# A change to a kernel

A Trainium2 kernel in Tile for eight cores. Each change is traced through the code before it is run; then its result is given, and at the end why.

## The inputs

From the reference program:

~~~python
kernel_name = 'mk_prb_d1_jaxref_r4_14a4fa'
~~~

The reference program's inputs, by name, type and shape, before any split over the cores:

~~~text
L0_attn_x: bfloat16 [1, 4096, 256]
L0_attn_in_proj_w: bfloat16 [1024, 256]
L0_attn_conv_w: bfloat16 [512, 1, 4]
L0_attn_conv_b: bfloat16 [512]
L0_attn_x_proj_w: bfloat16 [544, 512]
L0_attn_dt_proj_w: bfloat16 [512, 512]
L0_attn_dt_proj_b: bfloat16 [512]
L0_attn_A_log: bfloat16 [512, 16]
L0_attn_D: bfloat16 [512]
L0_attn_out_proj_w: bfloat16 [256, 512]
L0_ffn_gate_w: bfloat16 [256, 8]
L0_ffn_w1: bfloat16 [8, 256, 1024]
L0_ffn_w2: bfloat16 [8, 1024, 256]
~~~

## The kernel

This version passes the check below. Lines that stand in the diff are not repeated here, as marked.

~~~python
import concourse.bass as bass
import concourse.tile as tile
from concourse import mybir
from concourse.expressions import smax
BF = mybir.dt.bfloat16
F32 = mybir.dt.float32
ALU = mybir.AluOpType
ACT = mybir.ActivationFunctionType
GROUPS = [list(range(8))]
NCH = 4
# ... lines 11 to 16 stand in the diff
    nc = tc.nc
    x = ins["L0_attn_x"]
    w_in = ins["L0_attn_in_proj_w"]
    w_conv = ins["L0_attn_conv_w"]
    b_conv = ins["L0_attn_conv_b"]
    w_xp = ins["L0_attn_x_proj_w"]
    w_dt = ins["L0_attn_dt_proj_w"]
    b_dt = ins["L0_attn_dt_proj_b"]
    a_log = ins["L0_attn_A_log"]
    d_vec = ins["L0_attn_D"]
    w_out = ins["L0_attn_out_proj_w"]
    w_gate = ins["L0_ffn_gate_w"]
    w1 = ins["L0_ffn_w1"]
    w2 = ins["L0_ffn_w2"]
    out = outs[0]
    pid = nc.partition_id()
    bc_dram = [nc.dram_tensor(f"bc_dram{j}", [32, CT], BF) for j in range(NCH)]
    with (
        tc.sbuf_pool(name="const", bufs=1) as cp,
# ... lines 36 to 168 stand in the diff
        xact = cp.tile([128, 4, NCH, 128], BF, name="xact")
        zs = cp.tile([128, 4, NCH, 128], BF, name="zs")
# ... lines 171 to 205 stand in the diff
            with tc.collective(replica_groups=GROUPS, shared_outs=[rx[:], bc_dram[j][:, :]], sems=2) as cc:
                n = cc.remote_dma_broadcast_einops(bc_dram[j][:, :], bcs[j][:], remote_sem=cc.sems[0],
                                                   repeat="R s t -> S s (R t)")
                cc.wait_inc(cc.sems[0], n, acquire=[bc_dram[j][:, :]])
                n = 0
                for c in range(2):
                    n += cc.remote_dma_broadcast_einops(
# ... lines 213 to 335 stand in the diff
        def stage_c(j):
            gt = wp.tile([128, 4, 128], BF, name="gt", bufs=2)
            nc.vector.tensor_tensor(out=gt[:], in0=y_rx[j][:], in1=zs[:, :, j, :], op=ALU.mult)
            nc.vector.tensor_tensor(out=gt[:], in0=gt[:], in1=dxz[:, :, j, :], op=ALU.add)
# ... lines 340 to 396 stand in the diff
~~~

## The check

Each version is built for the chip and then run in the instruction-level simulator with its race detector on. The run must end, and the outputs must be finite and agree with the reference within bounds. A version can fail by a data race, a semaphore race, a deadlock, NaN or inf, wrong values, a read of memory that it has not written, or a refusal by the build. The simulator fills memory that was never written with NaN and refuses most reads of bytes that still belong to an earlier tile. Tile gives a tile its slot at its first write; tiles of one tag take their slots in the order in which the code first writes them, while other ready work may be reordered; a deadlock over slots is found when the kernel is built. The race detector takes semaphore waits and drains, with what follows from them, as order. Queue order serves between TensorE's matmuls and transposes, except in the row-tile case below; on another engine it does not order a compute instruction's write after an earlier compute instruction's read, whatever the distance. It also counts as data races, when nothing orders them, two engines on one PSUM bank and 32-partition quadrant, reads included; two matmuls from different row tiles of one tiling mode into one bank and quadrant; and two Pool instructions in which different Q7 cores both read or both write the same 16 partitions, the cores being counted from each operand's start partition. A wait on an engine's compute instruction covers its earlier compute instructions. Most reads of SBUF or PSUM bytes last written under another tensor's name are refused, padding included.

## Change 1, to the kernel above

~~~diff
--- before.py
+++ after.py
@@ -11,6 +11,7 @@
 CT = 1024
 NPAIR = 8
 NE = 8
+NWARM = 10
 def input_shard_spec():
     return {}
 def kernel(tc, ins, outs):
@@ -36,133 +37,40 @@
         tc.sbuf_pool(name="work", bufs=2) as wp,
         tc.psum_pool(name="psum", bufs=2) as pp,
     ):
-        def pa(shape, dt=F32):
-            return pp.tile(shape, dt, tag="pa", bufs=3, name="pa")
         xt = cp.tile([128, NCH, 256], BF, name="xt")
         xh = cp.tile([12, 256], BF, name="xh")
-        nc.sync.dma_start(out=xt[:, 0, :], in_=x[0, bass.ds(pid * 128, 128), :])
-        nc.sync.dma_start(out=xh[0:3, :], in_=x[0, bass.ds(smax(pid * 128 - 3, 0), 3), :])
-        for j in range(1, NCH):
-            nc.sync.dma_start(out=xh[3 * j:3 * j + 3, :], in_=x[0, bass.ds(pid * 128 + (CT * j - 3), 3), :])
         win_n = wp.tile([128, 8, 256], BF, name="win_n", bufs=1)
-        wiv = w_in[:, :].rearrange("(a p) k -> p a k", p=128)
-        nc.sync.dma_start(out=win_n[:, 0:4, :], in_=wiv[:, 0:4, :])
         cw = cp.tile([128, 4, 4], BF, name="cw")
         cb = cp.tile([128, 4], BF, name="cb")
         dtb = cp.tile([128, 4], BF, name="dtb")
         dv = cp.tile([128, 4], BF, name="dv")
-        nc.sync.dma_start(out=cw[:], in_=w_conv[:, 0, :].rearrange("(a p) k -> p a k", p=128))
         wnat = wp.tile([128, 2, 4, 512], BF, name="wnat", tag="hT", bufs=2)
         wxp_n = wnat[:, 0]
         wdt_n = wnat[:, 1]
         wxb_n = wp.tile([32, 512], BF, name="wxb_n", bufs=1)
-        nc.sync.dma_start(out=wdt_n, in_=w_dt[:, :].rearrange("(a p) k -> p a k", p=128))
-        nc.sync.dma_start(out=wxp_n, in_=w_xp[0:512, :].rearrange("(a p) k -> p a k", p=128))
-        nc.sync.dma_start(out=wxb_n[:], in_=w_xp[512:544, :])
-        nc.sync.dma_start(out=cb[:], in_=b_conv[:].rearrange("(a p) -> p a", p=128))
-        nc.sync.dma_start(out=dtb[:], in_=b_dt[:].rearrange("(a p) -> p a", p=128))
         al = cp.tile([128, 8], BF, name="al")
-        for c in range(2):
-            for a in range(4):
-                nc.sync.dma_start(
-                    out=al[64 * c + 16 * a:64 * c + 16 * a + 16, :],
-                    in_=a_log[bass.ds(pid * 16 + 128 * a, 16), 8 * c:8 * c + 8],
-                )
-        for j in range(1, NCH):
-            nc.sync.dma_start(out=xt[:, j, :], in_=x[0, bass.ds(pid * 128 + CT * j, 128), :])
-        nc.sync.dma_start(out=win_n[:, 4:8, :], in_=wiv[:, 4:8, :])
-        nc.sync.dma_start(out=dv[:], in_=d_vec[:].rearrange("(a p) -> p a", p=128))
         gw = cp.tile([128, 2, NE], BF, name="gw")
-        nc.sync.dma_start(out=gw[:], in_=w_gate[:, :].rearrange("(k p) e -> p k e", p=128))
         wout_n = wp.tile([128, 2, 512], BF, name="wout_n", bufs=1)
-        nc.sync.dma_start(out=wout_n[:], in_=w_out[:, :].rearrange("(a p) k -> p a k", p=128))
         ident = cp.tile([128, 128], BF, name="ident")
-        ones = cp.tile([128, 128], BF, name="ones")
-        nc.vector.memset(ones[:], 1.0)
-        nc.gpsimd.affine_select(out=ident[:], in_=ones[:], pattern=[[-1, 128]], compare_op=ALU.is_equal,
-                                fill=0.0, base=0, channel_multiplier=1)
+        ones = cp.tile([128, 512], BF, name="ones")
         sel = cp.tile([128, 2, 128], BF, name="sel")
-        nc.gpsimd.memset(sel[:], 0.0)
-        for h in range(2):
-            for c in range(2):
-                nc.gpsimd.tensor_copy(sel[64 * c:64 * c + 64, h, 64 * h:64 * h + 64],
-                                      ident[64 * c:64 * c + 64, 64 * c:64 * c + 64])
         hm = cp.tile([12, 8], F32, name="hm")
-        nc.gpsimd.memset(hm[:], 1.0)
-        nc.gpsimd.memset(hm[0:3, 0:1], 0.0)
         mhalf = cp.tile([128, 1], F32, name="mhalf")
-        nc.vector.memset(mhalf[:], -0.5)
         mv = cp.tile([128, NCH, 2], F32, name="mv")
         rstd = cp.tile([128, NCH], F32, name="rstd")
         xn = cp.tile([128, NCH, 256], BF, name="xn")
         xhn = cp.tile([12, 256], BF, name="xhn")
-        def layernorm(src, m_v, r_s, dst, P, mask=None):
-            st = wp.tile([128, 6], F32, name="st", bufs=3)
-            nc.vector.bn_stats(out=st[0:P, :], in_=src)
-            nc.vector.bn_aggr(out=m_v, in_=st[0:P, :])
-            nc.vector.tensor_scalar_add(st[0:P, 0:1], m_v[:, 1:2], 1e-5)
-            nc.gpsimd.tensor_tensor(out=r_s, in0=st[0:P, 0:1], in1=mhalf[0:P, :], op=ALU.pow)
-            if mask is not None:
-                nc.vector.tensor_tensor(out=r_s, in0=r_s, in1=mask, op=ALU.mult)
-            nc.vector.tensor_scalar(out=dst, in0=src, scalar1=m_v[:, 0:1], scalar2=r_s, op0=ALU.subtract, op1=ALU.mult)
         hmv = cp.tile([12, 2], F32, name="hmv")
         hrs = cp.tile([12, 1], F32, name="hrs")
-        layernorm(xt[:, 0, :], mv[:, 0, :], rstd[:, 0:1], xn[:, 0, :], 128)
-        layernorm(xh[:], hmv[:], hrs[:], xhn[:], 12, mask=hm[:, bass.ds(pid, 1)])
         xnT = cp.tile([128, 2, NCH, 131], BF, name="xnT")
-        def transpose_to(dst, src_list, rows=128, eng=None):
-            n = len(src_list)
-            ps = pp.tile([128, n, 128], BF, tag="pa", bufs=3, name="pt")
-            for i, s in enumerate(src_list):
-                nc.tensor.transpose(ps[:, i, 0:rows], s, ident[0:rows, 0:rows])
-            if eng == "act":
-                nc.scalar.copy(out=dst, in_=ps[:, :, 0:rows])
-            else:
-                nc.vector.tensor_copy(dst, ps[:, :, 0:rows])
         winT = cp.tile([128, 2, 1024], BF, name="winT")
-        for k in range(2):
-            transpose_to(winT[:, k, 0:512].rearrange("p (a q) -> p a q", a=4),
-                         [win_n[:, a, 128 * k:128 * k + 128] for a in range(4)], eng="act" if k else None)
-        transpose_to(xnT[:, :, 0, 3:131], [xn[:, 0, 128 * k:128 * k + 128] for k in range(2)])
-        hps = pp.tile([128, 2, 12], BF, tag="pa", bufs=3, name="hps")
-        for k in range(2):
-            nc.tensor.transpose(hps[:, k, :], xhn[:, 128 * k:128 * k + 128], ident[0:12, 0:12])
-        for k in range(2):
-            nc.vector.tensor_copy(xnT[:, k, :, 0:3], hps[:, k, :].rearrange("p (j t) -> p j t", j=NCH))
-        cwf = cp.tile([128, 4, 4], F32, name="cwf")
-        nc.vector.tensor_copy(cwf[:], cw[:])
-        cbf = cp.tile([128, 4], F32, name="cbf")
-        nc.vector.tensor_copy(cbf[:], cb[:])
-        dtbf = cp.tile([128, 4], F32, name="dtbf")
-        nc.vector.tensor_copy(dtbf[:], dtb[:])
-        dvf = cp.tile([128, 4], F32, name="dvf")
-        nc.vector.tensor_copy(dvf[:], dv[:])
         dcw = cp.tile([128, 4, 4, 128], BF, name="dcw")
         dcb = cp.tile([128, 4, 128], BF, name="dcb")
         ddt = cp.tile([128, 4, 128], BF, name="ddt")
-        for a in range(4):
-            for k in range(4):
-                nc.vector.tensor_scalar_mul(dcw[:, a, k, :], ident[:], cwf[:, a, k:k + 1])
-            nc.vector.tensor_scalar_mul(dcb[:, a, :], ident[:], cbf[:, a:a + 1])
-            nc.vector.tensor_scalar_mul(ddt[:, a, :], ident[:], dtbf[:, a:a + 1])
+        dvf = cp.tile([128, 4], F32, name="dvf")
         wdtT = cp.tile([128, 4, 512], BF, name="wdtT")
         wxbT = cp.tile([128, 4, 128], BF, name="wxbT")
         wcT = cp.tile([128, 4, 512], BF, name="wcT")
-        def prep_dt():
-            nc.gpsimd.memset(wxbT[:], 0.0)
-            for k in range(4):
-                transpose_to(wdtT[:, k, :].rearrange("p (a q) -> p a q", a=4),
-                             [wdt_n[:, a, 128 * k:128 * k + 128] for a in range(4)], eng="act" if k % 2 else None)
-            transpose_to(wxbT[:, :, 0:32], [wxb_n[:, 128 * k:128 * k + 128] for k in range(4)], rows=32)
-            for m in range(4):
-                ps = pa([128, 512])
-                for e in range(4):
-                    nc.tensor.matmul(ps[:], lhsT=wxp_n[:, e, 128 * m:128 * m + 128], rhs=wdtT[:, e, :],
-                                     start=(e == 0), stop=(e == 3))
-                if m % 2:
-                    nc.scalar.copy(out=wcT[:, m, :], in_=ps[:])
-                else:
-                    nc.vector.tensor_copy(wcT[:, m, :], ps[:])
         afl = cp.tile([128, 8], F32, name="afl")
         nega = cp.tile([128, 8], F32, name="nega")
         xin = cp.tile([128, 4, NCH, 131], BF, name="xin")
@@ -171,35 +79,160 @@
         tx = [cp.tile([128, 4, 2, 128], BF, name=f"tx{j}") for j in range(NCH)]
         bcs = [cp.tile([32, 128], BF, name=f"bcs{j}") for j in range(NCH)]
         rxs = [None] * NCH
-        def stage_a1(j):
+        xT = cp.tile([128, 2, NCH, 128], BF, name="xT")
+        comb = cp.tile([128, NCH, NE], F32, name="comb")
+        acc = cp.tile([128, NCH, 256], F32, name="acc")
+        woutT = cp.tile([128, 4, 256], BF, name="woutT")
+        dxz = cp.tile([128, 4, NCH, 128], BF, name="dxz")
+        wts = {}
+        hts = {}
+        ats = {}
+        bcb = {}
+        vs = {}
+        gs_ = {}
+        hprev = [None] * NPAIR
+        yps = [None] * NCH
+        y_rx = [None] * NCH
+        def copy(eng, out, in_):
+            if eng == "act":
+                nc.scalar.copy(out=out, in_=in_)
+            else:
+                nc.vector.tensor_copy(out, in_)
+        def h1(shape, dt=F32):
+            return pp.tile(shape, dt, tag="h1", bufs=2, name="h1")
+        def o2(shape, dt=F32):
+            return pp.tile(shape, dt, tag="o2", bufs=2, name="o2")
+        def pa(shape, dt=F32):
+            return pp.tile(shape, dt, tag="pa", bufs=1, name="pa")
+        def loads():
+            wiv = w_in[:, :].rearrange("(a p) k -> p a k", p=128)
+            nc.scalar.dma_start(out=win_n[:, 0:4, :], in_=wiv[:, 0:4, :])
+            nc.sync.dma_start(out=xt[:, 0, :], in_=x[0, bass.ds(pid * 128, 128), :])
+            nc.sync.dma_start(out=xh[0:3, :], in_=x[0, bass.ds(smax(pid * 128 - 3, 0), 3), :])
+            nc.scalar.dma_start(out=wdt_n, in_=w_dt[:, :].rearrange("(a p) k -> p a k", p=128))
+            for j in range(1, NCH):
+                nc.sync.dma_start(out=xh[3 * j:3 * j + 3, :], in_=x[0, bass.ds(pid * 128 + (CT * j - 3), 3), :])
+            nc.scalar.dma_start(out=wxp_n, in_=w_xp[0:512, :].rearrange("(a p) k -> p a k", p=128))
+            nc.sync.dma_start(out=cw[:], in_=w_conv[:, 0, :].rearrange("(a p) k -> p a k", p=128))
+            nc.sync.dma_start(out=cb[:], in_=b_conv[:].rearrange("(a p) -> p a", p=128))
+            nc.sync.dma_start(out=wxb_n[:], in_=w_xp[512:544, :])
+            nc.sync.dma_start(out=dtb[:], in_=b_dt[:].rearrange("(a p) -> p a", p=128))
+            av = a_log[:, :].rearrange("(a t) s -> a t s", a=4)
+            for c in range(2):
+                for a in range(4):
+                    nc.sync.dma_start(out=al[64 * c + 16 * a:64 * c + 16 * a + 16, :],
+                                      in_=a_log[bass.ds(pid * 16 + 128 * a, 16), 8 * c:8 * c + 8])
+            nc.sync.dma_start(out=xt[:, 1:4, :],
+                              in_=x[0, :, :].rearrange("(j t) d -> t j d", j=4)[bass.ds(pid * 128, 128), 1:4, :])
+            nc.sync.dma_start(out=win_n[:, 4:8, :], in_=wiv[:, 4:8, :])
+            nc.sync.dma_start(out=gw[:], in_=w_gate[:, :].rearrange("(k p) e -> p k e", p=128))
+            nc.sync.dma_start(out=dv[:], in_=d_vec[:].rearrange("(a p) -> p a", p=128))
+            nc.sync.dma_start(out=wout_n[:], in_=w_out[:, :].rearrange("(a p) k -> p a k", p=128))
+        def load_w1(e):
+            a1 = wp.tile([128, 2, 1024], BF, name="w1s", bufs=2)
+            nc.sync.dma_start(out=a1[:], in_=w1[e, :, :].rearrange("(k p) f -> p k f", p=128))
+            wts[1, e] = a1
+        def load_w2(e):
+            a2 = wp.tile([128, 8, 256], BF, name="w2s", bufs=2)
+            nc.sync.dma_start(out=a2[:], in_=w2[e, :, :].rearrange("(f p) d -> p f d", p=128))
+            wts[2, e] = a2
+        def constants():
+            nc.vector.memset(ones[:], 1.0)
+            nc.vector.memset(mhalf[:], -0.5)
+            nc.gpsimd.affine_select(out=ident[:], in_=ones[:, 0:128], pattern=[[-1, 128]], compare_op=ALU.is_equal,
+                                    fill=0.0, base=0, channel_multiplier=1)
+            nc.gpsimd.memset(hm[:], 1.0)
+            nc.gpsimd.memset(hm[0:3, 0:1], 0.0)
+            wps = pa([128, 512])
+            for _ in range(NWARM):
+                nc.tensor.matmul(wps[:], lhsT=ones[:, 0:128], rhs=ones[:], start=True, stop=True)
+        def constants2():
+            nc.gpsimd.memset(wxbT[:], 0.0)
+            nc.gpsimd.memset(sel[:], 0.0)
             for h in range(2):
-                ps = pa([128, 2, 131])
+                for c in range(2):
+                    nc.gpsimd.tensor_copy(sel[64 * c:64 * c + 64, h, 64 * h:64 * h + 64],
+                                          ident[64 * c:64 * c + 64, 64 * c:64 * c + 64])
+        def ln_a(src, m_v, r_s, P):
+            st = wp.tile([128, 6], F32, name="st", bufs=5)
+            nc.vector.bn_stats(out=st[0:P, :], in_=src)
+            nc.vector.bn_aggr(out=m_v, in_=st[0:P, :])
+            nc.vector.tensor_scalar_add(st[0:P, 0:1], m_v[:, 1:2], 1e-5)
+            nc.gpsimd.tensor_tensor(out=r_s, in0=st[0:P, 0:1], in1=mhalf[0:P, :], op=ALU.pow)
+        def ln_b(src, m_v, r_s, dst, mask=None):
+            if mask is not None:
+                nc.vector.tensor_tensor(out=r_s, in0=r_s, in1=mask, op=ALU.mult)
+            nc.vector.tensor_scalar(out=dst, in0=src, scalar1=m_v[:, 0:1], scalar2=r_s, op0=ALU.subtract, op1=ALU.mult)
+        def lna(j):
+            ln_a(xt[:, j, :], mv[:, j, :], rstd[:, j:j + 1], 128)
+        def lnb(j):
+            ln_b(xt[:, j, :], mv[:, j, :], rstd[:, j:j + 1], xn[:, j, :])
+        def transpose_to(dst, src_list, pool, rows=128, eng="dve"):
+            n = len(src_list)
+            ps = pool([128, n, 128], BF)
+            for i, s in enumerate(src_list):
+                nc.tensor.transpose(ps[:, i, 0:rows], s, ident[0:rows, 0:rows])
+            copy(eng, dst, ps[:, :, 0:rows])
+        def win_T(k, half, pool, eng):
+            transpose_to(winT[:, k, 512 * half:512 * half + 512].rearrange("p (a q) -> p a q", a=4),
+                         [win_n[:, 4 * half + a, 128 * k:128 * k + 128] for a in range(4)], pool, eng=eng)
+        def xn_T(j, pool, eng):
+            transpose_to(xnT[:, :, j, 3:131], [xn[:, j, 128 * k:128 * k + 128] for k in range(2)], pool, eng=eng)
+        def halo_T(pool):
+            hps = pool([128, 2, 12], BF)
+            for k in range(2):
+                nc.tensor.transpose(hps[:, k, :], xhn[:, 128 * k:128 * k + 128], ident[0:12, 0:12])
+            nc.vector.tensor_copy(xnT[:, :, :, 0:3], hps[:].rearrange("p k (j t) -> p k j t", j=NCH))
+        def diags():
+            idb = ident[:].unsqueeze(1).to_broadcast([128, 16, 128])
+            nc.vector.tensor_tensor(out=dcw[:].rearrange("p a k q -> p (a k) q"), in0=idb,
+                                    in1=cw[:].rearrange("p a k -> p (a k)").unsqueeze(2).to_broadcast([128, 16, 128]),
+                                    op=ALU.mult)
+        def diags2():
+            idb = ident[:].unsqueeze(1).to_broadcast([128, 4, 128])
+            for d, s in ((dcb, cb), (ddt, dtb)):
+                nc.vector.tensor_tensor(out=d[:], in0=idb, in1=s[:].unsqueeze(2).to_broadcast([128, 4, 128]),
+                                        op=ALU.mult)
+        def wdt_T(k, pool, eng):
+            transpose_to(wdtT[:, k, :].rearrange("p (a q) -> p a q", a=4),
+                         [wdt_n[:, a, 128 * k:128 * k + 128] for a in range(4)], pool, eng=eng)
+        def combine(m, pool, eng):
+            ps = pool([128, 512])
+            for e in range(4):
+                nc.tensor.matmul(ps[:], lhsT=wxp_n[:, e, 128 * m:128 * m + 128], rhs=wdtT[:, e, :],
+                                 start=(e == 0), stop=(e == 3))
+            copy(eng, wcT[:, m, :], ps[:])
+        def in_proj(j, pool, engs):
+            for h in range(2):
+                ps = pool([128, 2, 131])
                 for aa in range(2):
                     a = 2 * h + aa
                     for k in range(2):
                         nc.tensor.matmul(ps[:, aa, :], lhsT=winT[:, k, 128 * a:128 * a + 128], rhs=xnT[:, k, j, :],
                                          start=(k == 0), stop=(k == 1))
-                nc.vector.tensor_copy(xin[:, 2 * h:2 * h + 2, j, :], ps[:])
-            ps = pa([128, 4, 128])
+                copy(engs[h], xin[:, 2 * h:2 * h + 2, j, :], ps[:])
+        def conv(j, pool):
+            ps = pool([128, 4, 128])
             for a in range(4):
+                nc.tensor.matmul(ps[:, a, :], lhsT=dcb[:, a, :], rhs=ones[:, 0:128], start=True, stop=False)
                 for k in range(4):
                     nc.tensor.matmul(ps[:, a, :], lhsT=dcw[:, a, k, :], rhs=xin[:, a, j, k:k + 128],
-                                     start=(k == 0), stop=False)
-                nc.tensor.matmul(ps[:, a, :], lhsT=dcb[:, a, :], rhs=ones[:], start=False, stop=True)
+                                     start=False, stop=(k == 3))
             nc.scalar.activation(out=xact[:, :, j, :], in_=ps[:], func=ACT.Silu)
-        def stage_a2(j):
-            ps = pa([128, 4, 128])
+        def bcproj(j, pool, eng):
+            ps2 = pool([128, 128])
+            for m in range(4):
+                nc.tensor.matmul(ps2[:], lhsT=wxbT[:, m, :], rhs=xact[:, m, j, :], start=(m == 0), stop=(m == 3))
+            copy(eng, bcs[j][:], ps2[0:32, :])
+        def delta(j, pool):
+            ps = pool([128, 4, 128])
             for a in range(4):
+                nc.tensor.matmul(ps[:, a, :], lhsT=ddt[:, a, :], rhs=ones[:, 0:128], start=True, stop=False)
                 for m in range(4):
                     nc.tensor.matmul(ps[:, a, :], lhsT=wcT[:, m, 128 * a:128 * a + 128], rhs=xact[:, m, j, :],
-                                     start=(m == 0), stop=False)
-                nc.tensor.matmul(ps[:, a, :], lhsT=ddt[:, a, :], rhs=ones[:], start=False, stop=True)
+                                     start=False, stop=(m == 3))
             nc.scalar.activation(out=tx[j][:, :, 0, :], in_=ps[:], func=ACT.Softplus)
             nc.vector.tensor_tensor(out=tx[j][:, :, 1, :], in0=tx[j][:, :, 0, :], in1=xact[:, :, j, :], op=ALU.mult)
-            ps2 = pa([128, 128])
-            for m in range(4):
-                nc.tensor.matmul(ps2[:], lhsT=wxbT[:, m, :], rhs=xact[:, m, j, :], start=(m == 0), stop=(m == 3))
-            nc.vector.tensor_copy(bcs[j][:], ps2[0:32, :])
         def exchange(j):
             rx = wp.tile([128, 8, 2, 128], BF, name="rx", bufs=2)
             rxs[j] = rx
@@ -213,123 +246,117 @@
                         rx[64 * c:64 * c + 64], tx[j][:], remote_sem=cc.sems[1],
                         rearrange="R (S i) a b t -> S (a i) R b t", sizes=dict(i=16))
                 cc.wait_inc(cc.sems[1], n, acquire=[rx[:]])
-        def stage_z(j):
-            ps = pa([128, 4, 128])
+        def zproj(j, pool):
+            ps = pool([128, 4, 128])
             for a in range(4):
                 for k in range(2):
                     nc.tensor.matmul(ps[:, a, :], lhsT=winT[:, k, 512 + 128 * a:512 + 128 * a + 128],
                                      rhs=xnT[:, k, j, 3:131], start=(k == 0), stop=(k == 1))
             nc.scalar.activation(out=zs[:, :, j, :], in_=ps[:], func=ACT.Silu)
-        hprev = [None] * NPAIR
-        ats = {}
-        def exps(j):
-            for p in range(NPAIR):
-                at = wp.tile([128, CT], F32, name="at", bufs=8)
-                nc.scalar.activation(out=at[:].rearrange("p (r t) -> p r t", r=8), in_=rxs[j][:, :, 0, :],
-                                     func=ACT.Exp, scale=nega[:, p:p + 1])
-                ats[j, p] = at
-        y_rx = [None] * NCH
-        def scan(j):
-            yps = pp.tile([128, 512], F32, tag="y", bufs=1, name="yps")
-            for p in range(NPAIR):
-                bb = wp.tile([128, CT], BF, name="bb", bufs=4)
-                cb_ = wp.tile([128, CT], BF, name="cbt", bufs=4)
-                for c in range(2):
-                    r = 8 * c + p
-                    nc.sync.dma_start(out=bb[64 * c:64 * c + 64, :], in_=bc_dram[j][r, :].partition_broadcast(64))
-                    nc.sync.dma_start(out=cb_[64 * c:64 * c + 64, :],
-                                      in_=bc_dram[j][16 + r, :].partition_broadcast(64))
-                v = wp.tile([128, CT], BF, name="v", bufs=3)
-                ve = nc.gpsimd if p % 8 != 0 else nc.vector
-                ve.tensor_tensor(out=v[:].rearrange("p (r t) -> p r t", r=8), in0=rxs[j][:, :, 1, :],
-                                 in1=bb[:].rearrange("p (r t) -> p r t", r=8), op=ALU.mult)
-                h = wp.tile([128, CT], BF, name="h", bufs=10)
-                init = 0.0 if j == 0 else hprev[p][:, CT - 1:CT]
-                nc.vector.tensor_tensor_scan(out=h[:], data0=ats[j, p][:], data1=v[:], initial=init,
-                                             op0=ALU.mult, op1=ALU.add)
-                hprev[p] = h
-                g = wp.tile([128, CT], BF, name="g", bufs=3)
-                ge = nc.gpsimd if p % 4 == 2 else nc.vector
-                ge.tensor_tensor(out=g[:], in0=h[:], in1=cb_[:], op=ALU.mult)
-                for hh in range(2):
-                    nc.tensor.matmul(yps[:], lhsT=sel[:, hh, :], rhs=g[:, 512 * hh:512 * hh + 512],
-                                     start=(p == 0 and hh == 0), stop=(p == NPAIR - 1 and hh == 1))
+        def exp_(j, p):
+            at = wp.tile([128, CT], F32, name="at", bufs=8)
+            nc.scalar.activation(out=at[:].rearrange("p (r t) -> p r t", r=8), in_=rxs[j][:, :, 0, :],
+                                 func=ACT.Exp, scale=nega[:, p:p + 1])
+            ats[j, p] = at
+        def bcast(i):
+            j, p = divmod(i, NPAIR)
+            t = wp.tile([128, 2, CT], BF, name="bcb", bufs=4)
+            for c in range(2):
+                for m in range(2):
+                    r = 16 * m + 8 * c + p
+                    nc.sync.dma_start(out=t[64 * c:64 * c + 64, m, :], in_=bc_dram[j][r, :].partition_broadcast(64))
+            bcb[i] = t
+        def vmul(i, eng):
+            j, p = divmod(i, NPAIR)
+            v = wp.tile([128, CT], BF, name="v", bufs=3)
+            eng.tensor_tensor(out=v[:].rearrange("p (r t) -> p r t", r=8), in0=rxs[j][:, :, 1, :],
+                              in1=bcb[i][:, 0, :].rearrange("p (r t) -> p r t", r=8), op=ALU.mult)
+            vs[i] = v
+        def scan(i):
+            j, p = divmod(i, NPAIR)
+            h = wp.tile([128, CT], BF, name="h", bufs=10)
+            init = 0.0 if j == 0 else hprev[p][:, CT - 1:CT]
+            nc.vector.tensor_tensor_scan(out=h[:], data0=ats[j, p][:], data1=vs[i][:], initial=init,
+                                         op0=ALU.mult, op1=ALU.add)
+            hprev[p] = h
+        def gmul(i, eng):
+            p = i % NPAIR
+            g = wp.tile([128, CT], BF, name="g", bufs=3)
+            eng.tensor_tensor(out=g[:], in0=hprev[p][:], in1=bcb[i][:, 1, :], op=ALU.mult)
+            gs_[i] = g
+        def ymm(i, first, last):
+            j = i // NPAIR
+            if first:
+                yps[j] = pp.tile([128, 512], F32, tag="y", bufs=1, name="yps")
+            for hh in range(2):
+                nc.tensor.matmul(yps[j][:], lhsT=sel[:, hh, :], rhs=gs_[i][:, 512 * hh:512 * hh + 512],
+                                 start=(first and hh == 0), stop=(last and hh == 1))
+        ytxs = {}
+        def yevac(j, engs):
             ytx = wp.tile([64, CT], BF, name="ytx", bufs=2)
             for hh in range(2):
-                nc.vector.tensor_copy(ytx[:, 512 * hh:512 * hh + 512], yps[64 * hh:64 * hh + 64, :])
+                copy(engs[hh], ytx[:, 512 * hh:512 * hh + 512], yps[j][64 * hh:64 * hh + 64, :])
+            ytxs[j] = ytx
+        def ysend(j):
             yr = cp.tile([128, 4, 128], BF, name=f"yr{j}")
             y_rx[j] = yr
             with tc.collective(replica_groups=GROUPS, shared_outs=[yr[:]], sems=1) as cc:
-                n = cc.remote_dma_broadcast_einops(yr[:], ytx[:], remote_sem=cc.sems[0],
+                n = cc.remote_dma_broadcast_einops(yr[:], ytxs[j][:], remote_sem=cc.sems[0],
                                                    rearrange="R (a i) (S t) -> S (R i) a t", sizes=dict(i=16))
                 cc.wait_inc(cc.sems[0], n, acquire=[yr[:]])
-        xT = cp.tile([128, 2, NCH, 128], BF, name="xT")
-        comb = cp.tile([128, NCH, NE], F32, name="comb")
-        acc = cp.tile([128, NCH, 256], F32, name="acc")
-        def gating():
+        lo = wp.tile([128, NCH, NE], F32, name="lo", bufs=1)
+        mk = wp.tile([128, NCH, NE], F32, name="mk", bufs=1)
+        def gating_a(pool, eng):
             for j in range(NCH):
-                transpose_to(xT[:, :, j, :], [xt[:, j, 128 * k:128 * k + 128] for k in range(2)])
-            gs = pa([128, NE])
+                transpose_to(xT[:, :, j, :], [xt[:, j, 128 * k:128 * k + 128] for k in range(2)], pool, eng=eng)
+        def gating_b(pool):
+            lg = pool([128, NCH + 1, NE])
             for k in range(2):
-                nc.tensor.matmul(gs[:], lhsT=ones[:], rhs=gw[:, k, :], start=(k == 0), stop=(k == 1))
-            gss = wp.tile([128, NE], F32, name="gss", bufs=1)
-            nc.vector.tensor_copy(gss[:], gs[:])
-            lg = pa([128, NCH, NE])
+                nc.tensor.matmul(lg[:, NCH, :], lhsT=ones[:, 0:128], rhs=gw[:, k, :], start=(k == 0), stop=(k == 1))
             for j in range(NCH):
                 for k in range(2):
                     nc.tensor.matmul(lg[:, j, :], lhsT=xT[:, k, j, :], rhs=gw[:, k, :], start=(k == 0), stop=(k == 1))
-            nm = wp.tile([128, NCH], F32, name="nm", bufs=1)
-            nc.vector.tensor_scalar_mul(nm[:], mv[:, :, 0], -1.0)
-            lo = wp.tile([128, NCH, NE], F32, name="lo", bufs=1)
             m8 = wp.tile([128, NCH, 8], F32, name="m8", bufs=1)
-            mk = wp.tile([128, NCH, NE], F32, name="mk", bufs=1)
+            bc = [128, NCH, NE]
+            nc.vector.tensor_tensor(out=lo[:], in0=lg[:, NCH:NCH + 1, :].to_broadcast(bc),
+                                    in1=mv[:, :, 0:1].to_broadcast(bc), op=ALU.mult)
+            nc.vector.tensor_tensor(out=lo[:], in0=lg[:, 0:NCH, :], in1=lo[:], op=ALU.subtract)
+            nc.vector.tensor_tensor(out=lo[:], in0=lo[:], in1=rstd[:].unsqueeze(2).to_broadcast(bc), op=ALU.mult)
+            for j in range(NCH):
+                nc.vector.max(out=m8[:, j, :], in_=lo[:, j, :])
+            nc.vector.tensor_tensor(out=mk[:], in0=lo[:], in1=m8[:, :, 1:2].to_broadcast(bc), op=ALU.is_ge)
+            nc.vector.tensor_tensor(out=lo[:], in0=lo[:], in1=m8[:, :, 0:1].to_broadcast(bc), op=ALU.subtract)
+        def gating_c():
+            bc = [128, NCH, NE]
             sm = wp.tile([128, NCH], F32, name="sm", bufs=1)
-            for j in range(NCH):
-                nc.vector.scalar_tensor_tensor(out=lo[:, j, :], in0=gss[:], scalar=nm[:, j:j + 1], in1=lg[:, j, :],
-                                               op0=ALU.mult, op1=ALU.add)
-                nc.vector.tensor_scalar_mul(lo[:, j, :], lo[:, j, :], rstd[:, j:j + 1])
-                nc.vector.max(out=m8[:, j, :], in_=lo[:, j, :])
-                nc.vector.tensor_scalar(out=mk[:, j, :], in0=lo[:, j, :], scalar1=m8[:, j, 1:2], scalar2=None,
-                                        op0=ALU.is_ge)
-                nc.vector.tensor_scalar(out=lo[:, j, :], in0=lo[:, j, :], scalar1=m8[:, j, 0:1], scalar2=None,
-                                        op0=ALU.subtract)
             nc.scalar.activation(out=lo[:], in_=lo[:], func=ACT.Exp)
             nc.vector.tensor_tensor(out=lo[:], in0=lo[:], in1=mk[:], op=ALU.mult)
             nc.vector.reduce_sum(out=sm[:], in_=lo[:], axis=mybir.AxisListType.X)
             nc.vector.reciprocal(out=sm[:], in_=sm[:])
-            for j in range(NCH):
-                nc.vector.tensor_scalar_mul(comb[:, j, :], lo[:, j, :], sm[:, j:j + 1])
-        wts = {}
-        def load_expert(e):
-            a1 = wp.tile([128, 2, 1024], BF, name="w1s", bufs=2)
-            a2 = wp.tile([128, 8, 256], BF, name="w2s", bufs=2)
-            nc.sync.dma_start(out=a1[:], in_=w1[e, :, :].rearrange("(k p) f -> p k f", p=128))
-            nc.sync.dma_start(out=a2[:], in_=w2[e, :, :].rearrange("(f p) d -> p f d", p=128))
-            wts[e] = (a1, a2)
-        def expert(e):
-            a1, a2 = wts[e]
-            hT = wp.tile([128, 8, 512], BF, name="hT", tag="hT", bufs=2)
+            nc.vector.tensor_tensor(out=comb[:], in0=lo[:], in1=sm[:].unsqueeze(2).to_broadcast(bc), op=ALU.mult)
+        def unit_h(e, q):
+            if q == 0:
+                hts[e] = wp.tile([128, 8, 512], BF, name="hT", tag="hT", bufs=2)
+            ps = h1([128, 2, 512])
+            for f2 in range(2):
+                f = 2 * q + f2
+                for k in range(2):
+                    nc.tensor.matmul(ps[:, f2, :], lhsT=wts[1, e][:, k, 128 * f:128 * f + 128], rhs=xnT[:, k, :, 3:131],
+                                     start=(k == 0), stop=(k == 1))
+            nc.scalar.activation(out=hts[e][:, 2 * q:2 * q + 2, :], in_=ps[:], func=ACT.Gelu_apprx_tanh)
+        def unit_o(e, j):
+            ps = o2([128, 256])
             for f in range(8):
-                ps = pp.tile([128, NCH, 128], F32, tag="h1", bufs=2, name="h1")
-                for k in range(2):
-                    nc.tensor.matmul(ps[:], lhsT=a1[:, k, 128 * f:128 * f + 128], rhs=xnT[:, k, :, 3:131],
-                                     start=(k == 0), stop=(k == 1))
-                nc.scalar.activation(out=hT[:, f, :].rearrange("p (j t) -> p j t", j=NCH), in_=ps[:],
-                                     func=ACT.Gelu_apprx_tanh)
-            for j in range(NCH):
-                ps = pp.tile([128, 256], F32, tag="o2", bufs=2, name="o2")
-                for f in range(8):
-                    nc.tensor.matmul(ps[:], lhsT=hT[:, f, 128 * j:128 * j + 128], rhs=a2[:, f, :],
-                                     start=(f == 0), stop=(f == 7))
-                prev = xt[:, j, :] if e == 0 else acc[:, j, :]
-                nc.vector.scalar_tensor_tensor(out=acc[:, j, :], in0=ps[:], scalar=comb[:, j, e:e + 1], in1=prev,
-                                               op0=ALU.mult, op1=ALU.add)
-        woutT = cp.tile([128, 4, 256], BF, name="woutT")
-        dxz = cp.tile([128, 4, NCH, 128], BF, name="dxz")
-        def prep_out():
+                nc.tensor.matmul(ps[:], lhsT=hts[e][:, f, 128 * j:128 * j + 128], rhs=wts[2, e][:, f, :],
+                                 start=(f == 0), stop=(f == 7))
+            prev = xt[:, j, :] if e == 0 else acc[:, j, :]
+            nc.vector.scalar_tensor_tensor(out=acc[:, j, :], in0=ps[:], scalar=comb[:, j, e:e + 1], in1=prev,
+                                           op0=ALU.mult, op1=ALU.add)
+        def prep_out(pool, eng):
             for k in range(4):
                 transpose_to(woutT[:, k, :].rearrange("p (a q) -> p a q", a=2),
-                             [wout_n[:, a, 128 * k:128 * k + 128] for a in range(2)])
+                             [wout_n[:, a, 128 * k:128 * k + 128] for a in range(2)], pool, eng=eng)
+        def prep_dxz():
             for a in range(4):
                 nc.vector.scalar_tensor_tensor(out=dxz[:, a, :, :], in0=xact[:, a, :, :], scalar=dvf[:, a:a + 1],
                                                in1=zs[:, a, :, :], op0=ALU.mult, op1=ALU.mult)
@@ -340,57 +367,129 @@
             ps = pa([128, 256])
             for a in range(4):
                 nc.tensor.matmul(ps[:], lhsT=gt[:, a, :], rhs=woutT[:, a, :], start=(a == 0), stop=(a == 3))
+            nc.vector.tensor_tensor(out=acc[:, j, :], in0=ps[:], in1=acc[:, j, :], op=ALU.add)
+        def final(j):
             otx = wp.tile([128, 256], BF, name="otx", bufs=2)
-            nc.vector.tensor_tensor(out=otx[:], in0=ps[:], in1=acc[:, j, :], op=ALU.add)
+            nc.scalar.copy(out=otx[:], in_=acc[:, j, :])
             orx = wp.tile([128, 8, 256], BF, name="orx", bufs=2)
             with tc.collective(replica_groups=GROUPS, shared_outs=[orx[:]], sems=1) as cc:
                 n = cc.remote_dma_broadcast_einops(orx[:], otx[:], remote_sem=cc.sems[0], repeat="R p d -> S p R d")
                 cc.wait_inc(cc.sems[0], n, acquire=[orx[:]])
             nc.sync.dma_start(out=out[0, CT * j:CT * j + CT, :].rearrange("(r p) d -> p r d", p=128), in_=orx[:])
-        with tc.manual_schedule(engines={mybir.EngineType.Activation}):
+        V, P_ = nc.vector, nc.gpsimd
+        with tc.manual_schedule():
+            loads()
+            constants()
+            lna(0)
+            ln_a(xh[:], hmv[:], hrs[:], 12)
+            lnb(0)
+            ln_b(xh[:], hmv[:], hrs[:], xhn[:], mask=hm[:, bass.ds(pid, 1)])
+            constants2()
+            win_T(0, 0, o2, "act")
+            win_T(1, 0, o2, "act")
+            xn_T(0, h1, "dve")
+            halo_T(h1)
+            for k in range(4):
+                wdt_T(k, o2, "act")
+            diags()
+            in_proj(0, h1, ("dve", "dve"))
+            diags2()
+            combine(0, o2, "act")
+            combine(1, o2, "dve")
+            conv(0, h1)
+            transpose_to(wxbT[:, :, 0:32], [wxb_n[:, 128 * k:128 * k + 128] for k in range(4)], pa, rows=32)
+            combine(2, o2, "dve")
+            combine(3, o2, "dve")
+            bcproj(0, pa, "dve")
+            delta(0, h1)
+            exchange(0)
             nc.scalar.activation(out=afl[:], in_=al[:], func=ACT.Exp)
             nc.vector.tensor_scalar_mul(nega[:], afl[:], -1.0)
-            prep_dt()
-            stage_a1(0)
-            stage_a2(0)
-            exchange(0)
-            exps(0)
+            load_w1(0)
+            load_w2(0)
+            nc.vector.tensor_copy(dvf[:], dv[:])
             for j in range(1, NCH):
-                layernorm(xt[:, j, :], mv[:, j, :], rstd[:, j:j + 1], xn[:, j, :], 128)
-                transpose_to(xnT[:, :, j, 3:131], [xn[:, j, 128 * k:128 * k + 128] for k in range(2)])
-            for k in range(2):
-                transpose_to(winT[:, k, 512:1024].rearrange("p (a q) -> p a q", a=4),
-                             [win_n[:, 4 + a, 128 * k:128 * k + 128] for a in range(4)])
-            gating()
+                lna(j)
             for j in range(1, NCH):
-                stage_a1(j)
+                lnb(j)
+                xn_T(j, o2, "dve")
+            for j in (1, 2):
+                in_proj(j, h1, ("dve", "dve"))
+                conv(j, h1)
+            gating_a(o2, "dve")
+            for i in range(3):
+                bcast(i)
+            for p in range(NPAIR):
+                exp_(0, p)
+            gating_b(pa)
+            vmul(0, V)
+            vmul(1, V)
+            F = {}
+            def at(i, *fs):
+                F.setdefault(i, []).extend(fs)
+            L = lambda f, *a: (lambda: f(*a))
+            at(0, L(gating_c), L(in_proj, 3, h1, ("dve", "dve")), L(conv, 3, h1))
+            at(1, L(win_T, 0, 1, o2, "dve"), L(win_T, 1, 1, o2, "dve"))
+            at(2, L(zproj, 0, h1), L(zproj, 1, h1))
+            at(3, L(zproj, 2, h1), L(zproj, 3, h1))
+            at(3, L(bcproj, 1, pa, "dve"), L(delta, 1, h1))
+            at(4, L(bcproj, 2, pa, "dve"), L(delta, 2, h1), L(bcproj, 3, pa, "dve"), L(delta, 3, h1))
+            at(5, L(exchange, 1), L(load_w1, 1), L(load_w2, 1))
+            at(5, L(unit_h, 0, 0), L(unit_h, 0, 1))
+            at(6, L(unit_h, 0, 2), L(unit_h, 0, 3), L(prep_out, o2, "dve"))
+            at(7, *[L(exp_, 1, p) for p in range(6)])
+            at(7, L(unit_o, 0, 0), L(unit_o, 0, 1))
+            at(8, L(unit_o, 0, 2), L(unit_o, 0, 3), L(load_w1, 2), L(load_w2, 2), L(prep_dxz))
+            sched = [(8, (1, 2)), (16, (3, 4)), (24, (5, 6, 7))]
+            for b, es in sched:
+                j = b // 8
+                at(b, L(exp_, j, 6), L(exp_, j, 7))
+                at(b + 1, L(yevac, j - 1, ("act", "act")), L(ysend, j - 1))
+                if j < 3:
+                    at(b + 2, L(exchange, j + 1))
+                hu = [(e, q) for e in es for q in range(4)]
+                e0, e1 = es[0], es[1]
+                for k in range(4):
+                    at(b + 1 + k, L(unit_h, *hu[2 * k]), L(unit_h, *hu[2 * k + 1]))
+                ou = [(e, q) for e in es[:2] for q in range(4)]
+                for k in range(4):
+                    at(b + 5 + k, L(unit_o, *ou[2 * k]), L(unit_o, *ou[2 * k + 1]))
+                for n, e in enumerate((es[1] + 1, es[1] + 2)):
+                    if e < NE:
+                        at(b + 5 + n, L(load_w1, e))
+                        at(b + 7 + 2 * n, L(load_w2, e))
+                if j < 3:
+                    at(b + 6, *[L(exp_, j + 1, p) for p in range(3)])
+                    at(b + 7, *[L(exp_, j + 1, p) for p in range(3, 6)])
+            pend = []
+            gpool = (2, 5)
+            for i in range(32):
+                j, p = divmod(i, NPAIR)
+                if i + 3 < 32:
+                    bcast(i + 3)
+                if i + 2 < 32:
+                    vmul(i + 2, P_)
+                scan(i)
+                gp = p in gpool
+                gmul(i, P_ if gp else V)
+                pend.append((i + (2 if gp else 1), i))
+                rdy = sorted(t for t in pend if t[0] <= i)
+                if rdy:
+                    pend = [t for t in pend if t[0] > i]
+                    for _, q in rdy:
+                        ymm(q, q % 8 == 0, q % 8 == 7)
+                for f in F.get(i, []):
+                    f()
+            ymm(31, False, True)
+            yevac(3, ("act", "dve"))
+            ysend(3)
+            for i in sorted(k for k in F if k >= 32):
+                for f in F[i]:
+                    f()
+            for q in range(4):
+                unit_h(7, q)
+            for q in range(4):
+                unit_o(7, q)
             for j in range(NCH):
-                stage_z(j)
-            for j in range(1, NCH):
-                stage_a2(j)
-            load_expert(0)
-            scan(0)
-            exchange(1)
-            load_expert(1)
-            expert(0)
-            exps(1)
-            prep_out()
-            scan(1)
-            exchange(2)
-            for e in (1, 2):
-                load_expert(e + 1)
-                expert(e)
-            exps(2)
-            scan(2)
-            exchange(3)
-            for e in (3, 4, 5):
-                load_expert(e + 1)
-                expert(e)
-            exps(3)
-            load_expert(7)
-            for e in (6, 7):
-                expert(e)
-            for j in range(NCH - 1):
                 stage_c(j)
-            scan(3)
-            stage_c(3)
+                final(j)
~~~

### Trace

1. Hunks in order.
- Hunk 1 adds `NWARM = 10`.
- Hunk 2 moves the loads, constants and layernorm into functions, widens `ones` to [128, 512], and drops `cwf`, `cbf` and `dtbf`.
- Hunk 3 defines helpers for the PSUM tags: `h1` bufs 2, `o2` bufs 2, `pa` bufs 1; `y` keeps bufs 1 in the next hunk. It also splits the stages and reorders the bias matmuls.
- Hunk 4 splits the scan into `bcast`, `vmul`, `scan`, `gmul`, `ymm`, `yevac` and `ysend`. It merges `bb` and `cbt` into `bcb` [128, 2, CT], bufs 4, and vectorises the gating.
- Hunk 5 replaces the Activation-only manual schedule by `tc.manual_schedule()`, with a table `F` of callbacks run at the end of each loop trip.

2. PSUM space. The largest `h1` tile is `h1([128, 2, 512])`, F32, 4096 bytes = 2 banks; times 2 that is 4 banks. `o2` has at most [128, 512] F32, 1 bank times 2. `pa` takes 1 and `y` takes 1. The sum is 8 of 8 banks, so it fits. Each matmul in `unit_h` writes `ps[:, f2, :]`, 512 F32, exactly one bank.

3. SBUF growth. `ones` grows by 768 bytes and `st` by two small buffers. `bcb` is 4 x 4096 = 16 KiB, against 4 x 2048 twice before, so equal. Growth is small.

4. Do the reordered bias matmuls disturb accumulation? In `conv`, each `a` opens with `start=True` on the `dcb` matmul, then four taps follow with `start=False`, and only then does the next `a` begin. The Trainium skill's PSUM page says first_mm clears the written bits of the whole bank but not the data. Group a=0 is finished when a=1 clears, so its data stays. `delta`, and `lg` with its fifth column group in `gating_b`, are likewise sequential.

5. Are the new Vector operands legal? In `gating_b`, `in0=lg[...]` is the only PSUM input of its instruction; `mv` and `lo` are SBUF. `diags` multiplies two SBUF broadcasts, both starting at partition 0. The Pool instructions (`vmul`, `gmul`, pow, memset) take SBUF only. Nothing is refused here.

6. First writers. `ident` is written by `affine_select` after `ones`; `constants2` reads it for `sel`. `wxbT` is zeroed in `constants2`, before the transpose into columns 0:32. The whole of `xnT` columns 3:131 is written by `xn_T(0..3)` before `unit_h(0, 0)` at trip 5. The halo columns for all j come from `halo_T`. `winT` columns 512:1024 come at trip 1, before `zproj` at trip 2. `dvf` precedes `prep_dxz` at trip 8. `comb` comes from `gating_c` at trip 0, before `unit_o(0, 0)` at trip 7.

7. Expert weights and `hT`. `load_w1(2)` at trip 8 reuses expert 0's slot, whose `unit_h` calls run at trips 5 and 6. `load_w2(2)` comes after `unit_o(0, 3)` in trip 8. For b=8: w1 of 3 at trip 13 (`unit_h(1)` at 9 and 10), w2 of 3 at 15 (`unit_o(1)` at 13 and 14), w1 of 4 at 14, w2 of 4 at 17 (`unit_o(2)` at 15 and 16). For b=24: w1 of 7 at 29, w2 of 7 at 31. `hT` of expert 1 takes `wnat`'s slot, whose last readers are the `combine` calls. Each reuse follows its readers in code order.

8. Could the `y` slot deadlock? `ymm(7)` runs at trip 8. `pend` gives `(9, 8)`, so `ymm(8, True, ...)` writes `yps[1]` at trip 9, ahead of `at(b + 1, L(yevac, j - 1, ...))`, which reads `yps[0]` at the end of that same trip. With bufs=1 TensorE must wait for ACT's two copies. On ACT those copies stand behind `exp_(1, 6)` and `exp_(1, 7)`, which need `rxs[1]` and the `at` slots freed by `scan(6)` and `scan(7)`, and behind gelus of earlier TensorE work. None of them needs `ymm(8)`. As far as per-engine order goes, there is no cycle; it would become one only if all engines were held to one common order, which the printed lines do not show.

9. The ring slots `v`, `g`, `h`. At trip i, `vmul(i + 2)` takes the `v` of i-1, read by `scan(i-1)` one trip earlier. `gmul(i)` takes the `g` of i-3, whose `ymm` ran no later than trip i-1. `h` of i replaces i-10, last read by `scan(i-2)`. These close.

10. The exchanged operands: is `exchange(j)` ahead of every read of `rxs[j]` and `bc_dram[j]`? For `rxs[1]`, the first reader is `vmul(8)` at trip 6, after `at(5, L(exchange, 1), ...)`. That one holds.

For `bc_dram[j]` the reader is `bcast(i + 3)`, at the top of the trip:
- Chunk 0: `bcast(0..2)` before the loop, `exchange(0)` earlier still.
- Chunk 2: `bcast(16)` at trip 13, `exchange(2)` at b + 2 = 10.
- Chunk 3: `bcast(24)` at trip 21, `exchange(3)` at 18.
- Chunk 1: `bcast(8)` at trip 5, and `exchange(1)` is also at trip 5.

11. Trip 5 by hand. The body begins `if i + 3 < 32: bcast(i + 3)`, that is `bcast(8)`: `divmod(8, 8)` gives j=1, p=0. It issues four DMAs from rows r = 16m + 8c = 0, 16, 8, 24 of `bc_dram[1]`. Only afterwards, after `vmul(7)`, `scan(5)`, `gmul(5)` and `ymm`, does `for f in F.get(i, [])` run `exchange(1)`, the only printed writer of `bc_dram[1]`. In the code's order the read comes first, so the dependency recorded is write after read: the exchange waits for the read, not the reverse.

12. Could anything else fill `bc_dram[1]`? It is made by `nc.dram_tensor(f"bc_dram{j}", [32, CT], BF)`, neither input nor memset. `exchange(0)` writes `bc_dram[0]` only. The four rows are thus unwritten when `bcast(8)` is due. Could the scheduler move the DMA behind the exchange? The write-after-read edge forbids it, and manual order on the SP queue keeps it early. In the old code `exchange(1)` stood ahead of `scan(1)`, which did these loads inside; the new three-trip lead lost that order for chunk 1 only.

13. Consequence. `bcb[8]` would be filled from never-written bytes, on which `vmul(8)`, `scan(8)` and the state carried into chunks 2 and 3 depend. A race between a peer's early remote write and this read is possible only if the collective's ready signal did not follow the read; `shared_outs` lists `bc_dram[j]`, so the declared order covers it.

14. Weighing. The read of unwritten `bc_dram[1]` occurs on every schedule and every core, ahead of any NaN at an output. The `y` slot (step 8) is a lesser possibility of deadlock at the build. The forecast is failure by a read of never-written memory.

Verdict before the run: it reads memory that it has not written, or goes out of bounds (chance of passing: 4 in 100).

### Result

The version was refused by the build.

~~~text
ValueError: Not enough space for pool "work" with 142.5625 kb per partition, max_allocated=0 in MemoryType.SB. There was 142.34375 kb per partition left
Pool allocated at kernel.py:45
~~~

## Trying a fix

Pool "work" asks for 142.5625 KiB per partition, or 145984 bytes; 142.34375 KiB, or 145760, is left, so 224 bytes lack. The printed work tiles, rounded to 32 bytes, sum to exactly that request. Against the old kernel, work is unchanged: two more `st` buffers replace `gss` and `nm`. The const tiles gain 768 bytes from `ones` at [128, 512] and lose 128 with `cwf`, `cbf` and `dtbf`. Widening `ones` set it off. At least 224 bytes are needed without losing the warm-up. One `gt` buffer frees 1024, and Vector's add into `acc` already waits for the matmuls that read `gt` before the next `gt` is written. Steps 10 and 11 found a separate fault: `bcast(8)` precedes `exchange(1)`. Declaring the exchange at trip 4, after `delta(1)` at trip 3, supplies that order.

~~~diff
--- before.py
+++ after.py
@@ -362,5 +362,5 @@
                                                in1=zs[:, a, :, :], op0=ALU.mult, op1=ALU.mult)
         def stage_c(j):
-            gt = wp.tile([128, 4, 128], BF, name="gt", bufs=2)
+            gt = wp.tile([128, 4, 128], BF, name="gt", bufs=1)
             nc.vector.tensor_tensor(out=gt[:], in0=y_rx[j][:], in1=zs[:, :, j, :], op=ALU.mult)
             nc.vector.tensor_tensor(out=gt[:], in0=gt[:], in1=dxz[:, :, j, :], op=ALU.add)
@@ -435,5 +435,6 @@
             at(3, L(bcproj, 1, pa, "dve"), L(delta, 1, h1))
             at(4, L(bcproj, 2, pa, "dve"), L(delta, 2, h1), L(bcproj, 3, pa, "dve"), L(delta, 3, h1))
-            at(5, L(exchange, 1), L(load_w1, 1), L(load_w2, 1))
+            at(4, L(exchange, 1))
+            at(5, L(load_w1, 1), L(load_w2, 1))
             at(5, L(unit_h, 0, 0), L(unit_h, 0, 1))
             at(6, L(unit_h, 0, 2), L(unit_h, 0, 3), L(prep_out, o2, "dve"))
~~~

The request falls to 144960 bytes against 145760, leaving 800. The single `gt` slot adds no cycle, since its readers need nothing from the next `stage_c`. `exchange(1)` now follows its sources `bcs[1]` and `tx[1]` and precedes the loads of `bcast(8)`; its `rx` slot is still fresh. The main risk is the single `y` slot, whose next first write stands before `yevac` in code order. Per-engine order admits it, but the build has not yet tested that. Chance of passing: 69 in 100.

The patched version passed the check.

The build takes both pools and the run passes, so 800 spare bytes suffice and the single `y` slot closes. The patch cures the space fault. The exchange move was not tested alone, and the patched version was not run on a chip. It gives up the second `gt` slot, which Vector's order leaves without use here: its `acc` add already waits for that slot's readers. The width of `ones` is another place to save.

## Why change 1 failed

A partition holds both pools at once, and "const" is taken first, so its growth comes out of what "work" may have. "const" grew by 768 less 128, or 640 bytes. By that arithmetic the passing kernel had 416 bytes to spare, and that slack alone had protected a "work" pool whose total did not change.

A second rule concerns order: a DRAM read that stands in the code ahead of its only writer gets a write-after-read edge and reads unwritten bytes. The old order had `exchange(1)` ahead of `scan(1)` and its loads.

On a chip. The build refuses this version, so no program exists and nothing reaches a chip.

The trace in hindsight. Step 3 went wrong. It noted "`ones` grows by 768 bytes", called the growth small and formed no total, assuming slack that was never measured. It also left out the 128 bytes returned by the dropped float copies, and the 64 returned by `gss` and `nm`, which cancel the two new `st` buffers.

All the tiles shown of the two pools can be added up. The "const" tiles sum to 67072 bytes and the "work" tiles to 145984, together 213056. That is already 64 over the 208 KiB (212992) that the Trainium skill's SBUF page gives as roughly usable. The message implies 160 bytes more are taken, which the printed tiles do not account for. A sum this close had to be added up in bytes.

The fault in steps 10 to 12 follows from the printed order, but the build stopped first, so no run showed it. The patched version does not have it, since `at(4, L(exchange, 1))` puts the exchange ahead of the read in trip 5. The doubt in step 8 about the `y` slot did not come true: the patched version keeps that order and builds.

To carry over. When a change adds or widens tiles or buffers and the SBUF pools that are open together nearly fill a partition, add all of those pools in padded bytes against the usable size; here a net 640 bytes exceeded a slack of 416.
